# A change to a kernel

A Trainium2 kernel in raw Bass. Each change is traced through the code before it is run; then its result is given, and at the end why.

## The inputs

From the reference program:

~~~python
kernel_name = 'mk_seq_preln_d1_jaxref_r8_d4a0fb'
~~~

The reference program's inputs, by name, type and shape:

~~~text
L0_attn_x: float32 [2, 1024, 128]
L0_attn_Wq: float32 [512, 128]
L0_attn_Wk: float32 [512, 128]
L0_attn_Wv: float32 [1024, 128]
L0_attn_Wg: float32 [1024, 128]
L0_attn_Wo: float32 [128, 1024]
L0_attn_gn_weight: float32 [1024]
L0_attn_gn_bias: float32 [1024]
L0_ffn_centroids: float32 [8, 128]
L0_ffn_ln_g: float32 [8, 128]
L0_ffn_ln_b: float32 [8, 128]
L0_ffn_W1: float32 [8, 128, 512]
L0_ffn_b1: float32 [8, 512]
L0_ffn_W2: float32 [8, 512, 128]
L0_ffn_b2: float32 [8, 128]
~~~

## The kernel

This version passes the check below. Parts that the changes do not touch are left out, as marked.

~~~python
from contextlib import ExitStack
import numpy as np
import concourse.bass as bass
from concourse import mybir
F32 = mybir.dt.float32
F32R = mybir.dt.float32r
I32 = mybir.dt.int32
U32 = mybir.dt.uint32
ALU = mybir.AluOpType
ACT = mybir.ActivationFunctionType
AX = mybir.AxisListType
ds = bass.ds
P = 128
B, T, HID = 2, 1024, 128
H, D, V = 8, 64, 128
NC = T // P
HP = H // 2
E, F = 8, 512
FC = F // P
EPS = 1e-5
NTOK = B * T
NT = NTOK // P
SLOTS = NT + E - 1
RING = 4
LOADS = 8
ROW = 2 * HID + 8
ROWS = E * NTOK + (SLOTS - NT) * P
_at = 0
def _col(n):
    global _at
    _at += n
    return slice(_at - n, _at)
C_ID = _col(P)
C_COS = _col(NC * D)
C_SIN = _col(NC * D)
C_GV = _col(H)
C_EPS = _col(H)
C_GCV = _col(HP * V)
C_MASK = _col(H * P)
C_TRI = _col(P)
C_SLOT = _col(SLOTS)
C_SLOT_ROW = _col(SLOTS)
C_BASE = _col(E)
C_FIRST = _col(E)
C_STEP = _col(E * NT)
C_TOK = _col(NT)
C_ONES = _col(P)
C_ALL = _at
def constants():
# ... lines 50 to 54 left out
    cos = np.concatenate([np.cos(ang), np.cos(ang)], 1)
    sin = np.concatenate([-np.sin(ang), np.sin(ang)], 1)
    c[:, C_COS] = cos.reshape(NC, P, D).transpose(1, 0, 2).reshape(P, -1)
    c[:, C_SIN] = sin.reshape(NC, P, D).transpose(1, 0, 2).reshape(P, -1)
    gamma = 1.0 - 2.0 ** (-5.0 - np.arange(H, dtype=np.float64))
    c[:, C_GV] = gamma[None, :] ** (P - i)[:, None]
    c[:, C_EPS] = D * EPS * gamma[None, :] ** (-2.0 * i)[:, None]
    for half in range(2):
        c[half * D:(half + 1) * D, C_GCV] = np.repeat(gamma[half::2] ** P, V)
    causal = (i[None, :] >= i[:, None]).astype(np.float64)
    order = [2 * p + half for half in range(2) for p in range(HP)]
    c[:, C_MASK] = (causal[:, None, :] * gamma[order][None, :, None] ** -i[:, None, None].astype(np.float64)).reshape(P, -1)
    c[:, C_TRI] = i[:, None] < i[None, :]
    c[:, C_SLOT] = np.arange(SLOTS)
    c[:, C_SLOT_ROW] = P * np.arange(SLOTS)
# ... lines 70 to 76 left out
def preln_retention_moe_kernel(nc, x_in, wqkvg_in, wo_in, gn_in, cen_in, lng_in, lnb_in,
                               w1_in, b1_in, w2_in, b2_in, const_in, out):
    ctx = ExitStack()
    with ctx:
        def sb(name, shape, dt=F32):
            return ctx.enter_context(nc.sbuf_tensor(name, shape, dt))
        def sem(name):
            return ctx.enter_context(nc.semaphore(name))
        bucket = nc.dram_tensor("bucket", (ROWS, ROW), F32, kind="Internal").ap()
        cst = sb("cst", [P, C_ALL])
# ... lines 87 to 99 left out
        xn = sb("xn", [P, B, HID])
        xT_hi = sb("xT_hi", [P, B, P], F32R)
        xT_lo = sb("xT_lo", [P, B, P], F32R)
        rot = sb("rot", [P, 4, 512])
        rot_sin = sb("rot_sin", [P, 2, 512])
        kg = sb("kg", [P, B, 512])
        v_sb = sb("v_sb", [P, B, H * V])
        qkT = sb("qkT", [P, 4, 512])
        prob = sb("prob", [P, B, 2, 512])
        state = sb("state", [P, B, HP * V])
# ... lines 110 to 128 left out
        ve_u, rs_u, mean_u, nb_u = [small[:, 158 + 16 * k:174 + 16 * k].rearrange("p (b h) -> p b h", b=B) for k in range(4)]
        tmp_u = [small[:, 222 + 8 * k:230 + 8 * k] for k in range(3)]
        bankA, bankB, bankC, bankD = [ctx.enter_context(nc.psum_tensor(f"bank{c}", [P, 512], F32)) for c in "ABCD"]
        ring = [bankA, bankD, bankB, bankC]
        bankU = [[ctx.enter_context(nc.psum_tensor(f"bankU{b}{par}", [P, 512], F32)) for par in range(2)] for b in range(B)]
        route = sb("route", [P, 128])
        best, first = [route[:, 2 * k:2 * k + 2] for k in range(2)]
        eq, chosen, before, placed = [route[:, 16 + 16 * k:32 + 16 * k].rearrange("p (b e) -> p b e", b=B) for k in range(4)]
# ... lines 137 to 148 left out
        resid = sgf[:, 1536:2048].rearrange("p (r n) -> p r n", r=RING)
        exT = sgf[:, 2048:2048 + 2 * P].rearrange("p (a t) -> p a t", a=2)
        hidT = sgf[:, 2560:3584].rearrange("p (a c t) -> p a c t", a=2, c=FC)
        w1_cur = sb("w1_cur", [P, 2, F])
        w2_cur = sb("w2_cur", [P, RING, F])
        b1_cur = sb("b1_cur", [P, RING, FC])
        ident = cst[:, C_ID]
        cos_t = cst[:, C_COS].rearrange("p (n d) -> p n d", d=D)
        sin_t = cst[:, C_SIN].rearrange("p (n d) -> p n d", d=D)
        mask_t = cst[:, C_MASK].rearrange("p (a n) -> p a n", a=2)
        x_in_sem = [sem(f"x_in_sem{i}") for i in range(2)]
        id_in = sem("id_in")
        c_in = [sem(f"c_in{i}") for i in range(2)]
        w_in = [sem(f"w_in{i}") for i in range(3)]
        small_in = sem("small_in")
        wo_in_sem = sem("wo_in_sem")
# ... lines 165 to 172 left out
        qk_mm, rot_mul, rot_add = sem("qk_mm"), sem("rot_mul"), sem("rot_add")
        v_mm, v_done = sem("v_mm"), sem("v_done")
        qkT_mm, qkT_done = sem("qkT_mm"), sem("qkT_done")
        sc_mm, sc_done = sem("sc_mm"), sem("sc_done")
        u_mm, u_var, u_rstd, z_done = sem("u_mm"), sem("u_var"), sem("u_rstd"), sem("z_done")
        kg_done, decayed, st_mm, st_done = sem("kg_done"), sem("decayed"), sem("st_mm"), sem("st_done")
        zT_mm, za_done, y_done, y_dve = sem("zT_mm"), sem("za_done"), sem("y_done"), sem("y_dve")
        wo_mm, x2_done = sem("wo_mm"), sem("x2_done")
        z_var, z_rstd, z_nb, z2_done, rn_done, rs_done = (sem(n) for n in ("z_var", "z_rstd", "z_nb", "z2_done", "rn_done", "rs_done"))
# ... lines 182 to 198 left out
        def _(sp):
            def load_experts():
                sp.dma_start(w1[:, :], w1_in).then_inc(w1_in_sem, 16)
                sp.dma_start(w2[:, :, :, :], w2_in).then_inc(w2_in_sem, 16)
                sp.dma_start(b1[:, :], b1_in).then_inc(b_in[0], 16)
                sp.dma_start(b2_rep[:, :], b2_in.partition_broadcast(P)).then_inc(b_in[1], 16)
            x_rows = x_in.rearrange("b (n p) d -> p b n d", p=P)
            for b in range(B):
                sp.dma_start(x_all[:, b, 0:2, :], x_rows[:, b, 0:2, :]).then_inc(x_in_sem[0], 16)
            sp.dma_start(cst[:, C_ID], const_in[:, C_ID]).then_inc(id_in, 16)
            for i in range(3):
                sp.dma_start(w_raw[:, 1024 * i:1024 * i + 1024], wqkvg_in[:, 1024 * i:1024 * i + 1024]).then_inc(w_in[i], 16)
            sp.dma_start(cst[:, P:C_GCV.start], const_in[:, P:C_GCV.start]).then_inc(c_in[0], 16)
            for b in range(B):
                sp.dma_start(x_all[:, b, 2:NC, :], x_rows[:, b, 2:NC, :]).then_inc(x_in_sem[1], 16)
            sp.dma_start(cst[:, C_GCV.start:C_ALL], const_in[:, C_GCV.start:C_ALL]).then_inc(c_in[1], 16)
            sp.dma_start(gn[:, :, :], gn_in).then_inc(small_in, 16)
            sp.dma_start(cen[:, :], cen_in).then_inc(small_in, 16)
            sp.dma_start(lng[:, :], lng_in).then_inc(small_in, 16)
            sp.dma_start(lnb[:, :], lnb_in).then_inc(small_in, 16)
            sp.dma_start(wo[:, :, :], wo_in).then_inc(wo_in_sem, 16)
            sp.wait_ge(filled, 1)
            blocks = bucket[0:E * NTOK, :].rearrange("(e n p r) c -> p e n (r c)", e=E, n=NC, p=P)
            fill_row = fill[:, :].unsqueeze(1)
            for n in range(NC):
                if n == 2:
                    load_experts()
                sp.dma_start(blocks[:, :, n, :], fill_row.broadcast_to([P, E, 2 * ROW])).then_inc(fill_in[n], 16)
            sp.dma_start(bucket[E * NTOK:ROWS, :].rearrange("(k p) c -> p k c", p=P),
                         fill_row[:, :, 0:ROW].broadcast_to([P, SLOTS - NT, ROW])).then_inc(fill_in[NC - 1], 16)
# ... lines 229 to 237 left out
        def _(pool):
            chain = {"base": 0, "n": 0}
            def link(ins):
                chain["n"] += 1
                ins.then_inc(pool_chain, 1)
                pool.wait_ge(pool_chain, chain["base"] + chain["n"])
# ... lines 244 to 249 left out
            def rstd(out_ap, in_ap):
                return pool.tensor_tensor(out_ap, in_ap, half_row[:, 0:in_ap.shape[1]], ALU.pow)
            def rstd_heads(n, b):
                pool.wait_ge(u_var, 2 * n + b + 1)
                link(rstd(rs_u[:, b, :], ve_u[:, b, :]))
                pool.tensor_tensor(nb_u[:, b, :], mean_u[:, b, :], rs_u[:, b, :], ALU.mult).then_inc(u_rstd, 1)
            def decay_state(n, b):
                pool.wait_ge(u_mm, 2 * n + b + 1)
                pool.tensor_tensor(state[:, b, :], state[:, b, :], cst[:, C_GCV], ALU.mult).then_inc(decayed, 1)
            def rotate(n, i):
                pool.wait_ge(rot_mul, 4 * n + i + 1)
                pool.tensor_tensor(rot[:, i, :], rot[:, i, :], rot_sin[:, i % 2, :], ALU.add).then_inc(rot_add, 1)
            def gate(n, j):
                pool.wait_ge(za_done, 4 * n + j + 1)
                y = yT[:, 2 * j:2 * j + 2, :].rearrange("p h n -> p (h n)")
                pool.tensor_tensor(y, y, sg[:, ds(n % 2, 1), 2 * j:2 * j + 2, :].rearrange("p a h n -> p (a h n)"),
                                   ALU.mult).then_inc(y_done, 1)
            def weigh_keys(n, b):
                pool.wait_ge(rot_add, 4 * n + 2 * b + 2)
                pool.tensor_tensor(kg[:, b, :].rearrange("p (h d) -> p h d", h=H),
                                   rot[:, 2 * b + 1, :].rearrange("p (h d) -> p h d", h=H),
                                   cst[:, C_GV].unsqueeze(2).broadcast_to([P, H, D]), ALU.mult).then_inc(kg_done, 1)
            def name_rows(n):
                pool.tensor_copy(rows[:, :, 2 * HID:2 * HID + 1].rearrange("p b c -> p (b c)").bitcast(U32),
                                 cst[:, C_TOK][:, ds(n * B, B)]).then_inc(id_done, 1)
            def rows_ready(n):
                pool.wait_ge(to_row_done, n + 1)
                pool.wait_ge(rn_done, n + 1)
                pool.wait_ge(rs_done, n + 1)
                pool.wait_ge(id_done, n + 1)
            def to_bucket():
                for b in range(B):
                    pool.indirect_dma_start(out=bucket, in_=rows[:, b, :], in_offset=None,
                                            out_offset=bass.IndirectOffsetOnAxis(ap=to_row[:, b:b + 1], axis=0),
                                            bounds_check=last_row, oob_is_err=False).then_inc(pay_out[b], 16)
            def step(n, prev2, prev, cur, next1, next2):
                if prev:
                    gate(n - 1, 0)
                    if cur:
                        gate(n - 1, 1)
                if next1:
                    for i in range(4):
                        rotate(n + 1, i)
                if prev:
                    gate(n - 1, 2)
                    if cur:
                        gate(n - 1, 3)
                if prev2:
                    rows_ready(n - 2)
                if cur:
                    rstd_heads(n, 0)
                if prev2:
                    to_bucket()
                if cur:
                    if prev and next1:
                        decay_state(n, 0)
                        decay_state(n, 1)
                    rstd_heads(n, 1)
                if prev:
                    pool.wait_ge(z_var, n)
                    rstd(rs_z, tmp_z[2]).then_inc(z_rstd, 1)
                    pool.wait_ge(z_rstd, 2 * n - 1)
                    link(pool.tensor_tensor(pool_z, rs_z, rs_z, ALU.mult))
                    link(pool.tensor_tensor(pool_z, pool_z, var_z, ALU.mult))
                    link(pool.tensor_tensor(pool_z, pool_z, eps_x[:, 0:B], ALU.add))
                    rstd(rs2_z, pool_z).then_inc(z_rstd, 1)
                    if prev2:
                        for b in range(B):
                            pool.wait_ge(pay_out[b], 16 * n - 16)
                    name_rows(n - 1)
                    pool.wait_ge(z2_done, n)
                    pool.tensor_tensor(rows[:, :, 0:HID], x2[:, :, :], z2[:, :, :], ALU.add).then_inc(rs_done, 1)
                if next2:
                    for b in range(B):
                        pool.wait_ge(st_mm, 2 * n + b + 1)
                        weigh_keys(n + 1, b)
            def rstd_x(i, c):
                pool.wait_ge(x_var, i + 1)
                link(rstd(rs_x[:, c], ve_x[:, c]))
                pool.tensor_tensor(nb_x[:, c], mean_x[:, c], rs_x[:, c], ALU.mult).then_inc(x_nb, 1)
            rstd_x(0, slice(0, 2 * B))
            for i in range(4):
                rotate(0, i)
            for b in range(B):
                weigh_keys(0, b)
            rstd_x(1, slice(2 * B, NT))
            step(0, False, False, True, True, True)
            step(1, False, True, True, True, True)
# ... lines 338 to 373 left out
            def x_high(n):
                act.wait_ge(xT_mm, n + 1)
                act.activation(xT_hi[:, :, :].rearrange("p b t -> p (b t)"), bankU[0][1][:, 0:B * P], ACT.Copy).then_inc(xT_hi_done, 1)
            def normalise_heads(n, b):
                act.wait_ge(u_rstd, 2 * n + b + 1)
                for h in range(H):
                    a = act.activation(z[:, b, h * V:(h + 1) * V], bankU[b][h % 2][:, (h // 2) * V:(h // 2 + 1) * V], ACT.Identity,
                                       scale=rs_u[:, b, h:h + 1], bias=nb_u[:, b, h:h + 1])
                a.then_inc(z_done, 1)
            def open_gate(n, prev2):
                for j in range(4):
                    act.wait_ge(g_mm, 4 * n + j + 1)
                    if prev2:
                        act.wait_ge(y_done, 4 * n - 7 + j)
                    act.activation(sg[:, ds(n % 2, 1), 2 * j:2 * j + 2, :].rearrange("p a h n -> p (a h n)"),
                                   ring[j][:, :], ACT.Silu).then_inc(sg_done, 1)
            def weigh_heads(n, j):
                act.wait_ge(zT_mm, 4 * n + 1 + j)
                for h in (2 * j, 2 * j + 1):
                    a = act.activation(yT[:, h, :], bankU[j // 2][j % 2][:, (h % 2) * 256:(h % 2) * 256 + 256], ACT.Identity,
                                       scale=gn[:, 0, h:h + 1], bias=gn[:, 1, h:h + 1])
                a.then_inc(za_done, 1)
            def copy_z2(n, bank):
                act.wait_ge(z2T_mm, n + 1)
                act.activation(z2T[:, :, :].rearrange("p b t -> p (b t)"), bank[:, 0:B * P], ACT.Copy).then_inc(z2T_done, 1)
            def copy_logits(n, bank):
                act.wait_ge(lg_mm, n + 1)
                act.activation(logit[:, :, :].rearrange("p b e -> p (b e)"), bank[:, 256:256 + B * E], ACT.Copy).then_inc(lg_done, 1)
            def copy_v(n):
                for i in range(4):
                    act.wait_ge(v_mm, 4 * n + i + 1)
                    act.activation(v_sb[:, i // 2, 512 * (i % 2):512 * (i % 2) + 512], ring[i][:, :], ACT.Copy).then_inc(v_done, 1)
            def copy_qk(n):
                for i in range(4):
                    act.wait_ge(qkT_mm, 4 * n + i + 1)
                    act.activation(qkT[:, i, :], ring[i][:, :], ACT.Copy).then_inc(qkT_done, 1)
            def step(n, prev2, prev, cur, next1, next2):
                if prev:
                    for j in range(4):
                        weigh_heads(n - 1, j)
                        if j == 1 and not cur:
                            copy_logits(n - 2, bankB)
                if next1:
                    open_gate(n + 1, prev)
                if next2:
                    normalise_x(n + 2)
                if cur:
                    normalise_heads(n, 0)
                if next1:
                    copy_v(n + 1)
                if prev and next1:
                    copy_z2(n - 1, bankU[0][0])
                if next2:
                    x_high(n + 2)
                if next1:
                    copy_qk(n + 1)
                if prev and next1:
                    copy_logits(n - 1, bankU[0][0])
                if cur:
                    normalise_heads(n, 1)
                if not next1:
                    copy_z2(n - 1, bankB)
                if not cur:
                    copy_logits(n - 1, bankB)
# ... lines 438 to 476 left out
        def _(pe):
            def split3(out_ap, l_hi, l_lo, r_hi, r_lo):
                pe.matmul(out_ap, l_hi, r_hi, start=True, stop=False)
                pe.matmul(out_ap, l_hi, r_lo, start=False, stop=False)
                return pe.matmul(out_ap, l_lo, r_hi, start=False, stop=True)
            def x_turn(n):
                pe.wait_ge(xn_done, n + 1)
                for b in range(B):
                    mm = pe.transpose(bankU[0][1][:, b * P:(b + 1) * P], xn[:, b, :], ident)
                mm.then_inc(xT_mm, 1)
            def project_qk(n, free, values):
                pe.wait_ge(xT_lo_done, n + 1)
                for i in range(4):
                    pe.wait_ge(free, values[i])
                    s = slice(1024 + 512 * (i % 2), 1536 + 512 * (i % 2))
                    split3(ring[i][:, :], xT_hi[:, i // 2, :], xT_lo[:, i // 2, :], w_hi[:, s], w_lo[:, s]).then_inc(qk_mm, 1)
# ... lines 493 to 504 left out
            def project_v(n, prev2, prev):
                for i in range(4):
                    if not prev:
                        pe.wait_ge(rot_mul, 4 * n + i + 1)
                    elif i == 0:
                        if prev2:
                            pe.wait_ge(x2_done, n - 1)
                        else:
                            pe.wait_ge(sg_done, 4 * n + 1)
                    elif i >= 2:
                        pe.wait_ge(st_done, 2 * n - 3 + i)
                    else:
                        pe.wait_ge(sg_done, 4 * n + 2)
                    s = slice(2048 + 512 * (i % 2), 2560 + 512 * (i % 2))
                    split3(ring[i][:, :], xT_hi[:, i // 2, :], xT_lo[:, i // 2, :], w_hi[:, s], w_lo[:, s]).then_inc(v_mm, 1)
            def turn_z(n, logits_read, has_x):
                pe.wait_ge(z_done, 2 * n + 2)
                for j in range(4):
# ... lines 523 to 526 left out
                    for h in (2 * j, 2 * j + 1):
                        for b in range(B):
                            c = (h % 2) * 256 + b * P
                            mm = pe.transpose(bankU[j // 2][j % 2][:, c:c + P], z[:, b, h * V:(h + 1) * V], ident)
                    mm.then_inc(zT_mm, 1)
            def turn_qk(n):
                for i in range(4):
                    pe.wait_ge(rot_add, 4 * n + i + 1)
                    pe.wait_ge(v_done, 4 * n + i + 1)
                    for p in range(HP):
                        mm = pe.transpose(ring[i][:, p * P:(p + 1) * P], rot[:, i, p * P:(p + 1) * P], ident)
                    mm.then_inc(qkT_mm, 1)
            def rank_tokens(n, bank):
                pe.wait_ge(chosen_done, n + 1)
                o = bank[:, 0:B * E]
                pe.matmul(o, cst[:, C_TRI], chosen.rearrange("p b e -> p (b e)"), start=True, stop=False)
                pe.matmul(o, cst[:, C_ONES], before.rearrange("p b e -> p (b e)"), start=False, stop=True).then_inc(rank_mm, 1)
            def scores(n, b):
                pe.wait_ge(qkT_done, 4 * n + 2 * b + 2)
                for h in range(H):
                    par, p = h % 2, h // 2
                    q = qkT[par * D:(par + 1) * D, 2 * b, p * P:(p + 1) * P]
                    k = qkT[par * D:(par + 1) * D, 2 * b + 1, p * P:(p + 1) * P]
                    mm = pe.matmul(ring[2 * b + par][:, p * P:(p + 1) * P], k, q, start=True, stop=True)
                    if h >= H - 2:
                        mm.then_inc(sc_mm, 1)
            def project_out_pair(n, j):
                if j % 2 == 0:
                    pe.wait_ge(y_done, 4 * n + j // 2 + 1)
                else:
                    pe.wait_ge(y_dve, j // 2 + 1)
                for h in (2 * j, 2 * j + 1):
                    for b in range(B):
                        mm = pe.matmul([bankC, bankU[0][0]][b][:, 0:HID], yT[:, h, b * P:(b + 1) * P], wo[:, h, :],
                                       start=(h == 0), stop=(h == H - 1))
                return mm
# ... lines 563 to 569 left out
            def retain(n, b, prev):
# ... lines 571 to 580 left out
                for p in range(HP):
                    for par in range(2):
                        h = 2 * p + par
                        mm = pe.matmul(bankU[b][par][:, p * V:(p + 1) * V], prob[:, b, par, p * P:(p + 1) * P],
                                       v_sb[:, b, h * V:(h + 1) * V], start=not prev, stop=True, skip_group_check=True)
                mm.then_inc(u_mm, 1)
            def update_state(n, b):
                pe.wait_ge(kg_done, 2 * n + b + 1)
                pe.wait_ge(sg_done, 4 * n + 7 + b)
                for h in range(H):
                    par, p = h % 2, h // 2
                    mm = pe.matmul([bankB, bankC][b][par * D:(par + 1) * D, p * V:(p + 1) * V],
                                   kg[:, b, h * D:(h + 1) * D], v_sb[:, b, h * V:(h + 1) * V], start=True, stop=True)
                mm.then_inc(st_mm, 1)
            def turn_z2(n, bank):
                pe.wait_ge(z2_done, n + 1)
                for b in range(B):
                    mm = pe.transpose(bank[:, b * P:(b + 1) * P], z2[:, b, :], ident)
                mm.then_inc(z2T_mm, 1)
            def logits(n, bank):
                pe.wait_ge(z2T_done, n + 1)
                for b in range(B):
                    mm = pe.matmul(bank[:, 256 + b * E:256 + (b + 1) * E], z2T[:, b, :], cen[:, :], start=True, stop=True)
                mm.then_inc(lg_mm, 1)
            def step(n, prev2, prev, cur, next1, next2):
                if cur:
                    scores(n, 0)
                    scores(n, 1)
# ... lines 609 to 635 left out
                if prev and cur:
                    if next1:
                        pe.wait_ge(sg_done, 4 * n + 5)
                    else:
                        pe.wait_ge(sc_done, 4 * n + 1)
                    project_out(n - 1)
                if not cur:
                    project_out_pair(n - 1, 2)
                    project_out_pair(n - 1, 3).then_inc(wo_mm, 1)
                if next1:
                    update_state(n, 0)
                    update_state(n, 1)
                    project_v(n + 1, prev, True)
                    if prev:
                        pe.wait_ge(z_done, 2 * n + 1)
# ... lines 651 to 659 left out
                    pe.wait_ge(z_done, 2 * n + 1)
                    x_turn(n + 2)
                if next1:
                    turn_qk(n + 1)
                if next1 and prev:
                    logits(n - 1, bankU[0][0])
            pe.wait_ge(id_in, 16)
            x_turn(0)
            pe.wait_ge(w_lo_done, 1)
# ... lines 669 to 671 left out
            pe.wait_ge(w_lo_done, 3)
            project_v(0, False, False)
            x_turn(1)
            turn_qk(0)
            step(0, False, False, True, True, True)
            pe.wait_ge(c_in[1], 16)
            pe.wait_ge(small_in, 64)
            pe.wait_ge(wo_in_sem, 16)
            step(1, False, True, True, True, True)
            with pe.Fori(2, NC - 2) as n:
                step(n, True, True, True, True, True)
            step(NC - 2, True, True, True, True, False)
            step(NC - 1, True, True, True, False, False)
            step(NC, True, True, False, False, False)
            pe.wait_ge(x2_done, NC)
            rank_tokens(NC - 1, bankA)
            for i, a in enumerate((before, chosen)):
                mm = pe.matmul(bankC[:, 0:E], cst[:, C_ONES], a[:, B - 1, :], start=(i == 0), stop=(i == 1))
            mm.then_inc(totals_mm, 1)
            pe.wait_ge(rank_read, NC)
            def turn_rows(k):
                pe.wait_ge(e_in[k % LOADS], 16 * (k // LOADS + 1))
                if k >= 2:
                    pe.wait_ge(exT_done, k - 1)
                pe.transpose([bankA, bankB][k % 2][:, 0:P], erow[:, k % LOADS, HID:2 * HID], ident).then_inc(ezT_mm, 1)
# ... lines 697 to 728 left out
        def _(eng):
            chain = {"base": 0, "n": 0}
            def link(ins):
                chain["n"] += 1
                ins.then_inc(dve, 1)
                eng.wait_ge(dve, chain["base"] + chain["n"])
            def merge_stats(st, mean, tmp):
                eng.tensor_tensor(tmp[0], st[:, :, 1], st[:, :, 4], ALU.subtract)
                eng.tensor_tensor(tmp[1], st[:, :, 2], st[:, :, 5], ALU.add)
                link(eng.tensor_tensor(tmp[2], st[:, :, 1], st[:, :, 4], ALU.add))
                eng.tensor_scalar(mean, tmp[2], -0.5, None, ALU.mult)
                link(eng.tensor_tensor(tmp[0], tmp[0], tmp[0], ALU.mult))
                link(eng.scalar_tensor_tensor(out=tmp[1], in0=tmp[0], scalar=P / 4.0, in1=tmp[1], op0=ALU.mult, op1=ALU.add))
            def x_low(n):
                eng.wait_ge(xT_hi_done, n + 1)
                eng.tensor_tensor(xT_lo[:, :, :].rearrange("p b t -> p (b t)"), bankU[0][1][:, 0:B * P],
                                  xT_hi[:, :, :].rearrange("p b t -> p (b t)").bitcast(F32), ALU.subtract).then_inc(xT_lo_done, 1)
            def rotate(n, i, prev):
                eng.wait_ge(qk_mm, 4 * n + i + 1)
                src = ring[i][:, :].rearrange("p (h d) -> p h d", h=H)
                cos = cos_t[:, ds(n, 1), :].broadcast_to([P, H, D])
                if i % 2 and prev:
                    eng.wait_ge(kg_done, 2 * n - 1 + i // 2)
                eng.tensor_tensor(rot[:, i, :].rearrange("p (h d) -> p h d", h=H), src, cos, ALU.mult)
                if i >= 2:
                    eng.wait_ge(rot_add, 4 * n + i - 1)
                swapped = ring[i][:, :].rearrange("p (h s d) -> p h s d", h=H, s=2)[:, :, ::-1, :]
                sin = sin_t[:, ds(n, 1), :].rearrange("p a (s d) -> p a s d", s=2).broadcast_to([P, H, 2, D // 2])
                eng.tensor_tensor(rot_sin[:, i % 2, :].rearrange("p (h s d) -> p h s d", h=H, s=2), swapped, sin,
                                  ALU.mult).then_inc(rot_mul, 1)
            def head_stats(n, b):
                eng.wait_ge(u_mm, 2 * n + b + 1)
                for h in range(H):
                    ins = eng.bn_stats(st_u[:, b, h, :], bankU[b][h % 2][:, (h // 2) * V:(h // 2 + 1) * V])
                link(ins)
                merge_stats(st_u[:, b, :, :], mean_u[:, b, :], tmp_u)
                eng.scalar_tensor_tensor(out=ve_u[:, b, :], in0=tmp_u[1], scalar=1.0 / V, in1=cst[:, C_EPS],
                                         op0=ALU.mult, op1=ALU.add).then_inc(u_var, 1)
            def gate(n, j):
                eng.wait_ge(za_done, 4 * n + j + 1)
                y = yT[:, 2 * j:2 * j + 2, :].rearrange("p h n -> p (h n)")
                eng.tensor_tensor(y, y, sg[:, n % 2, 2 * j:2 * j + 2, :].rearrange("p h n -> p (h n)"), ALU.mult).then_inc(y_dve, 1)
            def state_add(n, b, has_prev):
                eng.wait_ge(st_mm, 2 * n + b + 1)
                bank = [bankB, bankC][b]
                if has_prev:
                    eng.wait_ge(decayed, 2 * n - 2 + b + 1)
                    ins = eng.tensor_tensor(state[:, b, :], bank[:, :], state[:, b, :], ALU.add)
                else:
                    ins = eng.tensor_copy(state[:, b, :], bank[:, :])
                ins.then_inc(st_done, 1)
            def per_token(ap, n):
                return ap.unsqueeze(2).broadcast_to([P, B, n])
            def place_tokens(n, bank):
                eng.wait_ge(rank_mm, n + 1)
                eng.tensor_tensor(placed, bank[:, 0:B * E].rearrange("p (b e) -> p b e", b=B), chosen,
                                  ALU.mult).then_inc(rank_read, 1)
                eng.wait_ge(rank_read, n + 1)
                with nc.allow_low_precision(reason="a sum of whole numbers below 2 ** 24, one of them not zero"):
                    eng.tensor_reduce(to_row[:, :], placed, AX.X, ALU.add).then_inc(to_row_done, 1)
# ... lines 789 to 798 left out
            def step(n, prev2, prev, cur, next1, next2):
                if cur:
                    for i in range(4):
                        eng.wait_ge(sc_mm, 4 * n + i + 1)
                        eng.tensor_tensor(prob[:, i // 2, i % 2, :], ring[i][:, :], mask_t[:, i % 2, :], ALU.mult).then_inc(sc_done, 1)
                if not cur:
                    gate(n - 1, 1)
                if prev2:
                    choose(n - 2)
                if not cur:
                    gate(n - 1, 3)
                if next1:
                    for i in range(4):
                        rotate(n + 1, i, True)
                if prev2 and (next1 or not cur):
                    place_tokens(n - 2, bankA)
                if cur:
                    head_stats(n, 0)
                    head_stats(n, 1)
                if cur and not next1:
                    place_tokens(n - 2, bankC)
                if prev:
                    eng.wait_ge(wo_mm, n)
                    if cur:
                        eng.tensor_tensor(x2[:, :, :], x_all[:, :, ds(n - 1, 1), :].rearrange("p b a d -> p b (a d)"),
                                          bankA[:, 0:B * HID].rearrange("p (b d) -> p b d", b=B), ALU.add).then_inc(x2_done, 1)
                    else:
                        for b in range(B):
                            ins = eng.tensor_tensor(x2[:, b, :], x_all[:, b, n - 1, :], [bankC, bankU[0][0]][b][:, 0:HID], ALU.add)
                        ins.then_inc(x2_done, 1)
                    eng.wait_ge(x2_done, n)
                    for b in range(B):
                        ins = eng.bn_stats(st_z[:, b, :], x2[:, b, :])
                    link(ins)
                    merge_stats(st_z, mean_z, tmp_z)
                    eng.tensor_scalar(var_z, tmp_z[1], 1.0 / P, None, ALU.mult)
                    eng.tensor_scalar(tmp_z[2], tmp_z[1], 1.0 / P, EPS, ALU.mult, ALU.add).then_inc(z_var, 1)
                if next1:
                    state_add(n, 0, prev)
                    state_add(n, 1, prev)
                if prev:
                    eng.wait_ge(z_rstd, 2 * n - 1)
                    for b in range(B):
                        ins = eng.tensor_scalar(z2[:, b, :], x2[:, b, :], mean_z[:, b:b + 1], rs_z[:, b:b + 1], ALU.add, ALU.mult)
                    ins.then_inc(z2_done, 1)
                    eng.wait_ge(z2_done, n)
                    if prev2:
                        for b in range(B):
                            eng.wait_ge(pay_out[b], 16 * n - 16)
                    eng.wait_ge(z_rstd, 2 * n)
                    for b in range(B):
                        ins = eng.tensor_scalar(rows[:, b, HID:2 * HID], z2[:, b, :], rs2_z[:, b:b + 1], None, ALU.mult)
                    ins.then_inc(rn_done, 1)
                if next2:
                    x_low(n + 2)
            def x_stats(i, n0, n1):
                eng.wait_ge(x_in_sem[i], 16 * B)
                for n in range(n0, n1):
                    for b in range(B):
                        ins = eng.bn_stats(st_x[:, n * B + b, :], x_all[:, b, n, :])
                link(ins)
                c = slice(n0 * B, n1 * B)
                merge_stats(st_x[:, c, :], mean_x[:, c], [t[:, c] for t in tmp_x])
                eng.tensor_scalar(ve_x[:, c], tmp_x[1][:, c], 1.0 / P, EPS, ALU.mult, ALU.add).then_inc(x_var, 1)
# ... lines 863 to 868 left out
                eng.tensor_tensor(w_lo[:, s], w_raw[:, s], w_hi[:, s].bitcast(F32), ALU.subtract).then_inc(w_lo_done, 1)
                if i == 0:
                    x_low(0)
            eng.wait_ge(c_in[0], 16)
            eng.wait_ge(c_in[1], 16)
            eng.tensor_copy(before[:, 1, :], cst[:, C_BASE])
            for i in range(4):
                rotate(0, i, False)
            x_stats(1, 2, NC)
            x_low(1)
            step(0, False, False, True, True, True)
            step(1, False, True, True, True, True)
            links = 4 + 2 * 4 + 6
            base = chain["n"]
            with eng.Fori(2, NC - 2) as n:
                chain.update(base=(n - 2) * links + base, n=0)
                step(n, True, True, True, True, True)
                assert chain["n"] == links, chain["n"]
# ... lines 887 to 929 left out
            def finish(k):
                eng.wait_ge(y_mm, k + 1)
                eng.wait_ge(resid_done, k + 1)
                if k >= RING:
                    eng.wait_ge(e_out[k % RING], 16 * (k // RING))
                eng.tensor_tensor(eout[:, k % RING, :], bankU[1][k % 2][:, 0:HID], resid[:, k % RING, :], ALU.add).then_inc(eo_done, 1)
# ... lines 936 to 945 left out
def kernel(L0_attn_x, L0_attn_Wq, L0_attn_Wk, L0_attn_Wv, L0_attn_Wg, L0_attn_Wo, L0_attn_gn_weight, L0_attn_gn_bias,
# ... lines 947 to 949 left out
    def a(v):
        return np.asarray(v)
# ... lines 952 to 967 left out
    args = [nc.dram_tensor(f"in_{n}", v.shape, mybir.dt.from_np(v.dtype), kind="ExternalInput").ap() for n, v in ins.items()]
    out = nc.dram_tensor("out", (B, T, HID), F32, kind="ExternalOutput").ap()
# ... lines 970 to 973 left out
~~~

## The check

Each version is built for the chip and then run in the instruction-level simulator with its race detector on. The run must end, and the outputs must be finite and agree with the reference within bounds. A version can fail by a data race, a semaphore race, a deadlock, NaN or inf, wrong values, a read of memory that it has not written, or a refusal by the build. The simulator fills memory that was never written with NaN and refuses most reads of bytes that still belong to an earlier tile.

## Change 1, to the kernel above

~~~diff
--- before.py
+++ after.py
@@ -33,10 +33,10 @@
 C_ID = _col(P)
 C_COS = _col(NC * D)
 C_SIN = _col(NC * D)
-C_GV = _col(H)
-C_EPS = _col(H)
-C_GCV = _col(HP * V)
-C_MASK = _col(H * P)
+C_EPS = _col(NC * H)
+C_KCOS = _col(NC * H * D // 2)
+C_KSIN = _col(NC * H * D)
+C_MASK = _col(P)
 C_TRI = _col(P)
 C_SLOT = _col(SLOTS)
 C_SLOT_ROW = _col(SLOTS)
@@ -57,13 +57,13 @@
     c[:, C_COS] = cos.reshape(NC, P, D).transpose(1, 0, 2).reshape(P, -1)
     c[:, C_SIN] = sin.reshape(NC, P, D).transpose(1, 0, 2).reshape(P, -1)
     gamma = 1.0 - 2.0 ** (-5.0 - np.arange(H, dtype=np.float64))
-    c[:, C_GV] = gamma[None, :] ** (P - i)[:, None]
-    c[:, C_EPS] = D * EPS * gamma[None, :] ** (-2.0 * i)[:, None]
-    for half in range(2):
-        c[half * D:(half + 1) * D, C_GCV] = np.repeat(gamma[half::2] ** P, V)
-    causal = (i[None, :] >= i[:, None]).astype(np.float64)
-    order = [2 * p + half for half in range(2) for p in range(HP)]
-    c[:, C_MASK] = (causal[:, None, :] * gamma[order][None, :, None] ** -i[:, None, None].astype(np.float64)).reshape(P, -1)
+    t = np.arange(T, dtype=np.float64) - T // 2
+    rise = (gamma[None, :] ** -t[:, None]).reshape(NC, P, H).transpose(1, 0, 2)
+    c[:, C_EPS] = (D * EPS * rise * rise).reshape(P, -1)
+    for cols, table in ((C_KCOS, cos[:, 0:D // 2]), (C_KSIN, sin)):
+        table = table.astype(np.float64).reshape(NC, P, 1, -1).transpose(1, 0, 2, 3)
+        c[:, cols] = (rise[:, :, :, None] * table).reshape(P, -1)
+    c[:, C_MASK] = i[None, :] >= i[:, None]
     c[:, C_TRI] = i[:, None] < i[None, :]
     c[:, C_SLOT] = np.arange(SLOTS)
     c[:, C_SLOT_ROW] = P * np.arange(SLOTS)
@@ -100,9 +100,9 @@
         xn = sb("xn", [P, B, HID])
         xT_hi = sb("xT_hi", [P, B, P], F32R)
         xT_lo = sb("xT_lo", [P, B, P], F32R)
-        rot = sb("rot", [P, 4, 512])
+        rot_q = sb("rot_q", [P, B, 512])
+        rot_k = sb("rot_k", [P, 2, B, 512])
         rot_sin = sb("rot_sin", [P, 2, 512])
-        kg = sb("kg", [P, B, 512])
         v_sb = sb("v_sb", [P, B, H * V])
         qkT = sb("qkT", [P, 4, 512])
         prob = sb("prob", [P, B, 2, 512])
@@ -149,15 +149,24 @@
         resid = sgf[:, 1536:2048].rearrange("p (r n) -> p r n", r=RING)
         exT = sgf[:, 2048:2048 + 2 * P].rearrange("p (a t) -> p a t", a=2)
         hidT = sgf[:, 2560:3584].rearrange("p (a c t) -> p a c t", a=2, c=FC)
-        w1_cur = sb("w1_cur", [P, 2, F])
-        w2_cur = sb("w2_cur", [P, RING, F])
+        w1_cur = qkT[:, 0:2, :]
+        w2_cur = v_sb[:, :, :].rearrange("p b (r n) -> p (b r) n", n=F)
         b1_cur = sb("b1_cur", [P, RING, FC])
         ident = cst[:, C_ID]
         cos_t = cst[:, C_COS].rearrange("p (n d) -> p n d", d=D)
         sin_t = cst[:, C_SIN].rearrange("p (n d) -> p n d", d=D)
-        mask_t = cst[:, C_MASK].rearrange("p (a n) -> p a n", a=2)
+        kcos_t = cst[:, C_KCOS].rearrange("p (n h d) -> p n h d", n=NC, h=H)
+        ksin_t = cst[:, C_KSIN].rearrange("p (n m) -> p n m", n=NC)
+        eps_t = cst[:, C_EPS].rearrange("p (n h) -> p n h", n=NC)
+        mask_t = cst[:, C_MASK].unsqueeze(1).broadcast_to([P, HP, P])
+        def rotated(n, i):
+            if i % 2 == 0:
+                return rot_q[:, i // 2, :]
+            return rot_k[:, ds(n % 2, 1), i // 2, :].rearrange("p a m -> p (a m)")
+        def rotated_at(odd, i):
+            return rot_k[:, odd, i // 2, :] if i % 2 else rot_q[:, i // 2, :]
         x_in_sem = [sem(f"x_in_sem{i}") for i in range(2)]
-        id_in = sem("id_in")
+        id_in, k_in = sem("id_in"), sem("k_in")
         c_in = [sem(f"c_in{i}") for i in range(2)]
         w_in = [sem(f"w_in{i}") for i in range(3)]
         small_in = sem("small_in")
@@ -175,7 +184,7 @@
         qkT_mm, qkT_done = sem("qkT_mm"), sem("qkT_done")
         sc_mm, sc_done = sem("sc_mm"), sem("sc_done")
         u_mm, u_var, u_rstd, z_done = sem("u_mm"), sem("u_var"), sem("u_rstd"), sem("z_done")
-        kg_done, decayed, st_mm, st_done = sem("kg_done"), sem("decayed"), sem("st_mm"), sem("st_done")
+        st_mm, st_done = sem("st_mm"), sem("st_done")
         zT_mm, za_done, y_done, y_dve = sem("zT_mm"), sem("za_done"), sem("y_done"), sem("y_dve")
         wo_mm, x2_done = sem("wo_mm"), sem("x2_done")
         z_var, z_rstd, z_nb, z2_done, rn_done, rs_done = (sem(n) for n in ("z_var", "z_rstd", "z_nb", "z2_done", "rn_done", "rs_done"))
@@ -208,15 +217,21 @@
             sp.dma_start(cst[:, C_ID], const_in[:, C_ID]).then_inc(id_in, 16)
             for i in range(3):
                 sp.dma_start(w_raw[:, 1024 * i:1024 * i + 1024], wqkvg_in[:, 1024 * i:1024 * i + 1024]).then_inc(w_in[i], 16)
-            sp.dma_start(cst[:, P:C_GCV.start], const_in[:, P:C_GCV.start]).then_inc(c_in[0], 16)
+            sp.dma_start(cst[:, P:C_KCOS.start], const_in[:, P:C_KCOS.start]).then_inc(c_in[0], 16)
+            for cols in (C_KCOS, C_KSIN):
+                s = slice(cols.start, cols.start + (cols.stop - cols.start) // 4)
+                sp.dma_start(cst[:, s], const_in[:, s]).then_inc(c_in[0], 16)
             for b in range(B):
                 sp.dma_start(x_all[:, b, 2:NC, :], x_rows[:, b, 2:NC, :]).then_inc(x_in_sem[1], 16)
-            sp.dma_start(cst[:, C_GCV.start:C_ALL], const_in[:, C_GCV.start:C_ALL]).then_inc(c_in[1], 16)
+            sp.dma_start(cst[:, C_MASK.start:C_ALL], const_in[:, C_MASK.start:C_ALL]).then_inc(c_in[1], 16)
             sp.dma_start(gn[:, :, :], gn_in).then_inc(small_in, 16)
             sp.dma_start(cen[:, :], cen_in).then_inc(small_in, 16)
             sp.dma_start(lng[:, :], lng_in).then_inc(small_in, 16)
             sp.dma_start(lnb[:, :], lnb_in).then_inc(small_in, 16)
             sp.dma_start(wo[:, :, :], wo_in).then_inc(wo_in_sem, 16)
+            for cols in (C_KCOS, C_KSIN):
+                s = slice(cols.start + (cols.stop - cols.start) // 4, cols.stop)
+                sp.dma_start(cst[:, s], const_in[:, s]).then_inc(k_in, 16)
             sp.wait_ge(filled, 1)
             blocks = bucket[0:E * NTOK, :].rearrange("(e n p r) c -> p e n (r c)", e=E, n=NC, p=P)
             fill_row = fill[:, :].unsqueeze(1)
@@ -253,22 +268,14 @@
                 pool.wait_ge(u_var, 2 * n + b + 1)
                 link(rstd(rs_u[:, b, :], ve_u[:, b, :]))
                 pool.tensor_tensor(nb_u[:, b, :], mean_u[:, b, :], rs_u[:, b, :], ALU.mult).then_inc(u_rstd, 1)
-            def decay_state(n, b):
-                pool.wait_ge(u_mm, 2 * n + b + 1)
-                pool.tensor_tensor(state[:, b, :], state[:, b, :], cst[:, C_GCV], ALU.mult).then_inc(decayed, 1)
             def rotate(n, i):
                 pool.wait_ge(rot_mul, 4 * n + i + 1)
-                pool.tensor_tensor(rot[:, i, :], rot[:, i, :], rot_sin[:, i % 2, :], ALU.add).then_inc(rot_add, 1)
+                pool.tensor_tensor(rotated(n, i), rotated(n, i), rot_sin[:, i % 2, :], ALU.add).then_inc(rot_add, 1)
             def gate(n, j):
                 pool.wait_ge(za_done, 4 * n + j + 1)
                 y = yT[:, 2 * j:2 * j + 2, :].rearrange("p h n -> p (h n)")
                 pool.tensor_tensor(y, y, sg[:, ds(n % 2, 1), 2 * j:2 * j + 2, :].rearrange("p a h n -> p (a h n)"),
                                    ALU.mult).then_inc(y_done, 1)
-            def weigh_keys(n, b):
-                pool.wait_ge(rot_add, 4 * n + 2 * b + 2)
-                pool.tensor_tensor(kg[:, b, :].rearrange("p (h d) -> p h d", h=H),
-                                   rot[:, 2 * b + 1, :].rearrange("p (h d) -> p h d", h=H),
-                                   cst[:, C_GV].unsqueeze(2).broadcast_to([P, H, D]), ALU.mult).then_inc(kg_done, 1)
             def name_rows(n):
                 pool.tensor_copy(rows[:, :, 2 * HID:2 * HID + 1].rearrange("p b c -> p (b c)").bitcast(U32),
                                  cst[:, C_TOK][:, ds(n * B, B)]).then_inc(id_done, 1)
@@ -301,9 +308,6 @@
                 if prev2:
                     to_bucket()
                 if cur:
-                    if prev and next1:
-                        decay_state(n, 0)
-                        decay_state(n, 1)
                     rstd_heads(n, 1)
                 if prev:
                     pool.wait_ge(z_var, n)
@@ -319,10 +323,6 @@
                     name_rows(n - 1)
                     pool.wait_ge(z2_done, n)
                     pool.tensor_tensor(rows[:, :, 0:HID], x2[:, :, :], z2[:, :, :], ALU.add).then_inc(rs_done, 1)
-                if next2:
-                    for b in range(B):
-                        pool.wait_ge(st_mm, 2 * n + b + 1)
-                        weigh_keys(n + 1, b)
             def rstd_x(i, c):
                 pool.wait_ge(x_var, i + 1)
                 link(rstd(rs_x[:, c], ve_x[:, c]))
@@ -330,8 +330,6 @@
             rstd_x(0, slice(0, 2 * B))
             for i in range(4):
                 rotate(0, i)
-            for b in range(B):
-                weigh_keys(0, b)
             rstd_x(1, slice(2 * B, NT))
             step(0, False, False, True, True, True)
             step(1, False, True, True, True, True)
@@ -529,12 +527,12 @@
                             c = (h % 2) * 256 + b * P
                             mm = pe.transpose(bankU[j // 2][j % 2][:, c:c + P], z[:, b, h * V:(h + 1) * V], ident)
                     mm.then_inc(zT_mm, 1)
-            def turn_qk(n):
+            def turn_qk(n, odd):
                 for i in range(4):
                     pe.wait_ge(rot_add, 4 * n + i + 1)
                     pe.wait_ge(v_done, 4 * n + i + 1)
                     for p in range(HP):
-                        mm = pe.transpose(ring[i][:, p * P:(p + 1) * P], rot[:, i, p * P:(p + 1) * P], ident)
+                        mm = pe.transpose(ring[i][:, p * P:(p + 1) * P], rotated_at(odd, i)[:, p * P:(p + 1) * P], ident)
                     mm.then_inc(qkT_mm, 1)
             def rank_tokens(n, bank):
                 pe.wait_ge(chosen_done, n + 1)
@@ -584,13 +582,12 @@
                         mm = pe.matmul(bankU[b][par][:, p * V:(p + 1) * V], prob[:, b, par, p * P:(p + 1) * P],
                                        v_sb[:, b, h * V:(h + 1) * V], start=not prev, stop=True, skip_group_check=True)
                 mm.then_inc(u_mm, 1)
-            def update_state(n, b):
-                pe.wait_ge(kg_done, 2 * n + b + 1)
+            def update_state(n, b, odd):
                 pe.wait_ge(sg_done, 4 * n + 7 + b)
                 for h in range(H):
                     par, p = h % 2, h // 2
                     mm = pe.matmul([bankB, bankC][b][par * D:(par + 1) * D, p * V:(p + 1) * V],
-                                   kg[:, b, h * D:(h + 1) * D], v_sb[:, b, h * V:(h + 1) * V], start=True, stop=True)
+                                   rotated_at(odd, 2 * b + 1)[:, h * D:(h + 1) * D], v_sb[:, b, h * V:(h + 1) * V], start=True, stop=True)
                 mm.then_inc(st_mm, 1)
             def turn_z2(n, bank):
                 pe.wait_ge(z2_done, n + 1)
@@ -602,7 +599,7 @@
                 for b in range(B):
                     mm = pe.matmul(bank[:, 256 + b * E:256 + (b + 1) * E], z2T[:, b, :], cen[:, :], start=True, stop=True)
                 mm.then_inc(lg_mm, 1)
-            def step(n, prev2, prev, cur, next1, next2):
+            def step(n, odd, prev2, prev, cur, next1, next2):
                 if cur:
                     scores(n, 0)
                     scores(n, 1)
@@ -643,8 +640,8 @@
                     project_out_pair(n - 1, 2)
                     project_out_pair(n - 1, 3).then_inc(wo_mm, 1)
                 if next1:
-                    update_state(n, 0)
-                    update_state(n, 1)
+                    update_state(n, 0, odd)
+                    update_state(n, 1, odd)
                     project_v(n + 1, prev, True)
                     if prev:
                         pe.wait_ge(z_done, 2 * n + 1)
@@ -660,7 +657,7 @@
                     pe.wait_ge(z_done, 2 * n + 1)
                     x_turn(n + 2)
                 if next1:
-                    turn_qk(n + 1)
+                    turn_qk(n + 1, 1 - odd)
                 if next1 and prev:
                     logits(n - 1, bankU[0][0])
             pe.wait_ge(id_in, 16)
@@ -672,17 +669,18 @@
             pe.wait_ge(w_lo_done, 3)
             project_v(0, False, False)
             x_turn(1)
-            turn_qk(0)
-            step(0, False, False, True, True, True)
+            turn_qk(0, 0)
+            step(0, 0, False, False, True, True, True)
             pe.wait_ge(c_in[1], 16)
             pe.wait_ge(small_in, 64)
             pe.wait_ge(wo_in_sem, 16)
-            step(1, False, True, True, True, True)
-            with pe.Fori(2, NC - 2) as n:
-                step(n, True, True, True, True, True)
-            step(NC - 2, True, True, True, True, False)
-            step(NC - 1, True, True, True, False, False)
-            step(NC, True, True, False, False, False)
+            step(1, 1, False, True, True, True, True)
+            with pe.Fori(1, NC // 2 - 1) as m:
+                for odd in range(2):
+                    step(2 * m + odd, odd, True, True, True, True, True)
+            step(NC - 2, 0, True, True, True, True, False)
+            step(NC - 1, 1, True, True, True, False, False)
+            step(NC, 0, True, True, False, False, False)
             pe.wait_ge(x2_done, NC)
             rank_tokens(NC - 1, bankA)
             for i, a in enumerate((before, chosen)):
@@ -743,18 +741,20 @@
                 eng.wait_ge(xT_hi_done, n + 1)
                 eng.tensor_tensor(xT_lo[:, :, :].rearrange("p b t -> p (b t)"), bankU[0][1][:, 0:B * P],
                                   xT_hi[:, :, :].rearrange("p b t -> p (b t)").bitcast(F32), ALU.subtract).then_inc(xT_lo_done, 1)
-            def rotate(n, i, prev):
+            def rotate(n, i):
                 eng.wait_ge(qk_mm, 4 * n + i + 1)
-                src = ring[i][:, :].rearrange("p (h d) -> p h d", h=H)
-                cos = cos_t[:, ds(n, 1), :].broadcast_to([P, H, D])
-                if i % 2 and prev:
-                    eng.wait_ge(kg_done, 2 * n - 1 + i // 2)
-                eng.tensor_tensor(rot[:, i, :].rearrange("p (h d) -> p h d", h=H), src, cos, ALU.mult)
+                src = ring[i][:, :].rearrange("p (h s d) -> p h s d", h=H, s=2)
+                dst = rotated(n, i).rearrange("p (h s d) -> p h s d", h=H, s=2)
+                if i % 2:
+                    cos = kcos_t[:, ds(n, 1), :, :].rearrange("p a h d -> p (a h) d").unsqueeze(2).broadcast_to([P, H, 2, D // 2])
+                    sin = ksin_t[:, ds(n, 1), :].rearrange("p a (h s d) -> p (a h) s d", h=H, s=2)
+                else:
+                    cos = cos_t[:, ds(n, 1), :].rearrange("p a (s d) -> p a s d", s=2).broadcast_to([P, H, 2, D // 2])
+                    sin = sin_t[:, ds(n, 1), :].rearrange("p a (s d) -> p a s d", s=2).broadcast_to([P, H, 2, D // 2])
+                eng.tensor_tensor(dst, src, cos, ALU.mult)
                 if i >= 2:
                     eng.wait_ge(rot_add, 4 * n + i - 1)
-                swapped = ring[i][:, :].rearrange("p (h s d) -> p h s d", h=H, s=2)[:, :, ::-1, :]
-                sin = sin_t[:, ds(n, 1), :].rearrange("p a (s d) -> p a s d", s=2).broadcast_to([P, H, 2, D // 2])
-                eng.tensor_tensor(rot_sin[:, i % 2, :].rearrange("p (h s d) -> p h s d", h=H, s=2), swapped, sin,
+                eng.tensor_tensor(rot_sin[:, i % 2, :].rearrange("p (h s d) -> p h s d", h=H, s=2), src[:, :, ::-1, :], sin,
                                   ALU.mult).then_inc(rot_mul, 1)
             def head_stats(n, b):
                 eng.wait_ge(u_mm, 2 * n + b + 1)
@@ -762,7 +762,8 @@
                     ins = eng.bn_stats(st_u[:, b, h, :], bankU[b][h % 2][:, (h // 2) * V:(h // 2 + 1) * V])
                 link(ins)
                 merge_stats(st_u[:, b, :, :], mean_u[:, b, :], tmp_u)
-                eng.scalar_tensor_tensor(out=ve_u[:, b, :], in0=tmp_u[1], scalar=1.0 / V, in1=cst[:, C_EPS],
+                eng.scalar_tensor_tensor(out=ve_u[:, b, :], in0=tmp_u[1], scalar=1.0 / V,
+                                         in1=eps_t[:, ds(n, 1), :].rearrange("p a h -> p (a h)"),
                                          op0=ALU.mult, op1=ALU.add).then_inc(u_var, 1)
             def gate(n, j):
                 eng.wait_ge(za_done, 4 * n + j + 1)
@@ -772,7 +773,6 @@
                 eng.wait_ge(st_mm, 2 * n + b + 1)
                 bank = [bankB, bankC][b]
                 if has_prev:
-                    eng.wait_ge(decayed, 2 * n - 2 + b + 1)
                     ins = eng.tensor_tensor(state[:, b, :], bank[:, :], state[:, b, :], ALU.add)
                 else:
                     ins = eng.tensor_copy(state[:, b, :], bank[:, :])
@@ -800,7 +800,8 @@
                 if cur:
                     for i in range(4):
                         eng.wait_ge(sc_mm, 4 * n + i + 1)
-                        eng.tensor_tensor(prob[:, i // 2, i % 2, :], ring[i][:, :], mask_t[:, i % 2, :], ALU.mult).then_inc(sc_done, 1)
+                        eng.tensor_tensor(prob[:, i // 2, i % 2, :].rearrange("p (h n) -> p h n", h=HP),
+                                          ring[i][:, :].rearrange("p (h n) -> p h n", h=HP), mask_t, ALU.mult).then_inc(sc_done, 1)
                 if not cur:
                     gate(n - 1, 1)
                 if prev2:
@@ -809,7 +810,7 @@
                     gate(n - 1, 3)
                 if next1:
                     for i in range(4):
-                        rotate(n + 1, i, True)
+                        rotate(n + 1, i)
                 if prev2 and (next1 or not cur):
                     place_tokens(n - 2, bankA)
                 if cur:
@@ -869,17 +870,18 @@
                 eng.tensor_tensor(w_lo[:, s], w_raw[:, s], w_hi[:, s].bitcast(F32), ALU.subtract).then_inc(w_lo_done, 1)
                 if i == 0:
                     x_low(0)
-            eng.wait_ge(c_in[0], 16)
+            eng.wait_ge(c_in[0], 48)
             eng.wait_ge(c_in[1], 16)
             eng.tensor_copy(before[:, 1, :], cst[:, C_BASE])
             for i in range(4):
-                rotate(0, i, False)
+                rotate(0, i)
             x_stats(1, 2, NC)
             x_low(1)
             step(0, False, False, True, True, True)
             step(1, False, True, True, True, True)
             links = 4 + 2 * 4 + 6
             base = chain["n"]
+            eng.wait_ge(k_in, 32)
             with eng.Fori(2, NC - 2) as n:
                 chain.update(base=(n - 2) * links + base, n=0)
                 step(n, True, True, True, True, True)
~~~

### Trace

1. The diff, hunk by hunk.
- Columns: `C_GV`, `C_GCV` and the two-half mask go. `C_EPS` becomes 64 wide, `C_KCOS` 8*8*64//2 = 2048, `C_KSIN` 8*8*64 = 4096, `C_MASK` 128.
- `constants`: tables `rise`, `C_EPS`, `C_KCOS`, `C_KSIN`, and a 0/1 `C_MASK`.
- Buffers: `rot` and `kg` become `rot_q` [P,2,512] and `rot_k` [P,2,2,512]. `w1_cur` and `w2_cur` become views of `qkT` and `v_sb`.
- Views `kcos_t`, `ksin_t`, `eps_t`, `mask_t`; helpers `rotated` and `rotated_at`; new semaphore `k_in`; `kg_done` and `decayed` removed.
- SP: `c_in[0]` gets three DMAs, and `k_in` two late ones.
- Pool: `decay_state` and `weigh_keys` removed; `rotate` uses `rotated`.
- PE: `turn_qk`, `update_state` and `step` take `odd`; the loop is unrolled by two.
- DVE: `rotate`, `head_stats`, `state_add` and the mask multiply change; waits become `c_in[0]` 48 and a `k_in` 32 before the loop.

2. Arithmetic of the tables. `t` runs from -512 to 511 and the smallest gamma is 0.96875, so `rise` spans about 9e-8 to 1.1e7. Keys carry gamma^-t, so a head's output is the true one times gamma^-t of its query. Its variance therefore needs epsilon times gamma^-2t, which is `D * EPS * rise * rise`. With global factors the state needs no decay. Values stay far inside fp32. `C_MASK` has the key on the partition and the query on the column, matching `pe.matmul(..., k, q, ...)`. The values agree.

3. Shapes. `kcos_t[:, ds(n, 1), :, :]` is [P,1,8,32], merged to [P,8,32], then broadcast to [P,8,2,32]; `src` and `dst` are the same shape. `ksin_t` gives [P,8,2,32]. The multiply has one PSUM input (`ring[i]`) and one SBUF input, within the Trainium skill's PSUM page limit of one PSUM tensor input for VectorE. `mask_t` is [P,4,128] against both rearranged operands. Pool's `rotate` touches only SBUF. These operands fit.

4. Does dropping `kg_done` let `rot_k` be overwritten early? `rotate(n + 1, i)` in DVE step n writes half (n+1)%2, last holding chunk n-1. It waits for `qk_mm`, from `project_qk(n + 1)` in PE step n. `update_state(n - 1)` stands in PE step n-1, and the skill's tensor engine page says matmuls start and complete in program order. For n = 2: chunk 3 overwrites chunk 1, read by `update_state(1)` in step 1. The wait on `qk_mm` closes it. `rot_q` is read by `turn_qk(n)` in step n-1 and closes the same way. The exact position of `project_qk` in step is unprinted, but `project_qk(n + 1)` belongs to step n.

5. Does `update_state(n, b, odd)` read finished keys? `turn_qk(n, ...)` earlier in PE order waited `rot_add` up to 4n+4. Parities: `turn_qk(0, 0)`, step 0 turns chunk 1 with odd 1, step 1 turns chunk 2 with 0, the loop has 2m+odd for m = 1, 2 (chunks 2..5), then steps 6 and 7 with 0 and 1. They match n % 2.

6. Does dropping `decayed` expose `state`? The write in `state_add(n, b)` follows `head_stats(n, 0)` and `head_stats(n, 1)` on DVE, which wait `u_mm` up to 2n+2, so `retain(n)` has read. For its read of its own earlier write, the `st_mm` wait stands behind `update_state(n)`, which follows `project_v(n)`, whose i = 3 waited `st_done` 2n. For n = 1 that is 2. Ordered both ways.

7. Are the late-loaded key tables waited for before use? The early DMAs are `s = slice(cols.start, cols.start + (cols.stop - cols.start) // 4)`. For `C_KCOS` that is 512 columns; one chunk is 8*32 = 256, so chunks 0 and 1. For `C_KSIN` it is 1024 columns at 512 a chunk: again chunks 0 and 1. These are covered by `eng.wait_ge(c_in[0], 48)`. Chunks 2 to 7 come from the second pair, counted on `k_in`.

8. DVE by hand. `rotate(0, i)` reads chunk 0. `step(0, ...)` has next1 and calls `rotate(1, i)`: chunk 1, loaded. `step(1, ...)` has next1 and calls `rotate(2, i)`. At i = 1 and 3 this reads `kcos_t[:, ds(2, 1)]`, columns 512..767 of `C_KCOS`, and `ksin_t` columns 1024..1535 of `C_KSIN`. Both are written only by the `k_in` DMAs. The wait `eng.wait_ge(k_in, 32)` stands after `step(1, ...)`, before the loop, so one step too late.

9. Does another edge order that read? `rotate` waits `qk_mm` and `rot_add`. PE waits `c_in[1]`, `small_in` and `wo_in_sem` before its step 1, none raised by those DMAs. The `k_in` DMAs are issued after the `wo` DMA on SP, so its count shows nothing of them; the skill's DMA page says completion is not FIFO per issuing engine, and only the full semaphore count shows the data landed. SP waits `filled` afterwards, not `k_in`. No printed line outside DVE waits `k_in`, and the semaphore is new in this diff. Could the fill path cover it? `fill_in` counts other DMAs, and no printed line waits for it before that read. The DMA write and the DVE read of chunk 2 are unordered.

10. Remaining places. The loop's `chain` count does not see the `k_in` wait, and `links` is unchanged because none of the removed DVE waits was a link. `eps_t` lies in `P:C_KCOS.start`, covered by `c_in[0]`. `w1_cur` on `qkT` and `w2_cur` on `v_sb` fit in shape ([P,2,512], [P,4,512]); the ordering of their fills rests on the unprinted `fetch_weights`. SBUF grows by 4784*4 - 3072*4 = 6848 bytes per partition, and the total cannot be formed.

11. Weighing. The unwaited read in `rotate(2, 1)` and `rotate(2, 3)` is certain as an ordering gap on every schedule. If the DMA were late the read would be of unwritten memory. SP issues it early, so the data has probably landed by then, and the race detector is the first to object. The forecast is a data race on the constants tile between the `k_in` DMAs and DVE's step 1.

Verdict before the run: it fails with a data race (chance of passing: 4 in 100).

### Result

The version failed with a data race.

~~~text
RaceCondition: Single-core race (core 0)
READ(cst) without proper synchronization with prior op WRITE(cst) that updates k_in to 16, but this READ only waited on k_in >= 0. The prior op is SDMA packets on HWDGE queue of SP (qSPDynamicHW) engines 0,1,2,3,4,5,6,7,8,9,10,11,12,13,14,15 (#17 on engine 0).
Prior Instruction I-69 :  SP DMACopy out=[dt.float32@cst_set+1728:[[7950, 128], [1, 1536]]] in=[dt.float32@in_constants_set+1728:[[7950, 128], [1, 1536]]] queue=qSPDynamicHW mode=Copy oob_is_err=True cce_op=AluOpType.bypass single_packet=False ant_dge_precooked=True  update:S[k_in]+=16
Current Instruction I-3814 : DVE TensorTensor wait:S[qk_mm]>=10 out=[dt.float32@rot_k_set:[[2048, 128], [1, 512]]] in=[dt.float32@bankD_set:[[512, 128], [1, 512]], dt.float32@cst_set+1728:[[7950, 128], [32, 8], [0, 2], [1, 32]]] op=AluOpType.mult 
~~~

## Trying a fix

Step 8 found this fault. `qk_mm` >= 10 is `rotate(2, 1)`, reading `cst` from column 1728, which I-69 writes under `k_in`. The repair must make DVE wait for `k_in` 32 before `step(1, ...)`, which also covers `rotate(2, 3)` and the `C_KSIN` reads.

~~~diff
--- before.py
+++ after.py
@@ -879,8 +879,8 @@
             x_low(1)
             step(0, False, False, True, True, True)
+            eng.wait_ge(k_in, 32)
             step(1, False, True, True, True, True)
             links = 4 + 2 * 4 + 6
             base = chain["n"]
-            eng.wait_ge(k_in, 32)
             with eng.Fori(2, NC - 2) as n:
                 chain.update(base=(n - 2) * links + base, n=0)
~~~

Both `k_in` DMAs together give 32, and all later DVE reads of those columns now follow the wait. SP issues them before `sp.wait_ge(filled, 1)`, so no deadlock is expected. `links` and `base` do not count the wait. What remains is the reuse of `qkT` and `v_sb` by `w1_cur` and `w2_cur`, whose fills are unprinted and may hide a second race. A pass is the more likely outcome. Chance of passing: 80 in 100.

The patched version passed the check.

The pass confirms that the wait for `k_in` 32 before `step(1, ...)` orders the reads, and that the unprinted fills behind `w1_cur` and `w2_cur` raise no error here. The patched version was not run on a chip. The patch cures the fault. It orders slightly more than the fault needs: the mask multiplies of step 1 and `rotate(2, 0)` read no late column, yet now stand behind the tables.

## Why change 1 failed

The message gives the fault: DVE's read of the late columns had no wait on `k_in`. The rule is the one that step 9 quotes: only the full completion count shows that the data has landed, and completion is not FIFO per issuing engine.

Before the change one DMA brought the cosine and sine tables of all chunks, and DVE waited for `c_in[0]` 16 before its first `rotate`; no table that `rotate` reads arrived in parts.

A chip has the same gap: a late DMA would let DVE read whatever the columns held before (not run).

The trace in hindsight. The forecast of a data race on the constants tile was right. Steps 7 and 8 decided it and hold. Step 9's doubt, whether another edge orders the pair, is settled by the message's `k_in >= 0`.

Steps 4 and 6 rest partly on left-out lines, the place of `project_qk` in `step` and the state reads in `retain`. The passing run raised no race there, and the patched version leaves those lines as they are. "has probably landed" in step 11 is a guess. The `ksin_t` read of chunk 2, also in step 8, is likely a second unordered pair; the patched version covers it with the same wait. Step 10 could form no SBUF total; the patched version adds no buffer and builds.

To carry over. When a table load is split so that a later part has its own semaphore, find the first step whose look-ahead index (here `n + 1`) reaches that part, and check that a full-count wait, or another edge that follows from one, stands before that step's first read of the part. A wait before the loop does not cover the steps that the code runs ahead of the loop.
